# A change to a kernel

A Trainium2 kernel in raw Bass. Each change is traced through the code before it is run; then its result is given, and at the end why.

## The inputs

From the reference program:

~~~python
kernel_name = 'mk_xattn_ffn_d1_seqx_r4_bff9a6'
~~~

The reference program's inputs, by name, type and shape:

~~~text
x: float32 [8, 112, 256]
ctx_1024: float32 [8, 375, 256]
mask_Bx1xSxS2_ff0: float32 [8, 1, 112, 375]
L0_xattn_wo_w: float32 [256, 256]
L0_xattn_wo_b: float32 [256]
L0_ffn_gw: float32 [256, 32]
L0_ffn_gb: float32 [32]
L0_ffn_w1: float32 [32, 256, 128]
L0_ffn_b1: float32 [32, 128]
L0_ffn_w3: float32 [32, 256, 128]
L0_ffn_b3: float32 [32, 128]
L0_ffn_w2: float32 [32, 128, 256]
L0_ffn_b2: float32 [32, 256]
L0_ffn_sw1: float32 [256, 256]
L0_ffn_sb1: float32 [256]
L0_ffn_sw3: float32 [256, 256]
L0_ffn_sb3: float32 [256]
L0_ffn_sw2: float32 [256, 256]
L0_ffn_sb2: float32 [256]
~~~

## The kernel

This version passes the check below. Parts that the changes do not touch are left out, as marked.

~~~python
from contextlib import ExitStack
import concourse.bass as bass
from concourse import mybir
ALU = mybir.AluOpType
# ... lines 5 to 11 stand in the diff
TOPK = 4
KEEP_GROUPS = 4
GROUPS = 8
EPS = 1e-5
BIG = 3.0e38
def xattn_moe_kernel(nc, x, ctx, mask, wo_w, wo_b, gw, gb, w1, b1, w3, b3, w2, b2,
                     sw1, sb1, sw3, sb3, sw2, sb2, out):
    B, S, D = x.shape
# ... lines 20 to 22 left out
    KP = SK // KT
    DH = D // HEADS
    DK = D // P
    E, _, INTER = w1.shape
    VC = 32
    NSH = sw1.shape[1] // INTER
    NE = E + NSH
    GE = E // GROUPS
    T = B * S
    NCH = 2
    CB = B // NCH
    CT = CB * S
# ... lines 35 to 38 left out
    RING = 2 * HPQ
# ... lines 40 to 48 left out
    def closing(p):
        b, r = p // QPB, p % QPB
        if p < NQ and r < 3 and b + 1 < B:
            return [(("k0", "k1", "q")[r], b + 1)]
        if p < NQ and r == 3 and b:
# ... lines 54 to 60 stand in the diff
        def sem(name):
# ... lines 62 to 77 stand in the diff
        stats = sb("stats", [S, B, 6])
        mv = sb("mv", [S, B, 2])
# ... lines 80 to 86 stand in the diff
        bias_in = sem("bias_in")
        wo_in = sem("wo_in")
        ctx_in = [sem("ctx_in0"), sem("ctx_in1")]
        mask_in = [sem("mask_in0"), sem("mask_in1")]
        ident_zero = sem("ident_zero")
        ident_ok = sem("ident_ok")
# ... lines 93 to 100 left out
        dve_step2 = sem("dve_step2")
# ... lines 102 to 113 left out
        att_ok = sem("att_ok")
        projected = sem("projected")
        prj_ok = sem("prj_ok")
        x2_ok = sem("x2_ok")
# ... lines 118 to 130 stand in the diff
            kT = sba("kT", [P, 2, DK, SK])
            qT = sba("qT", [P, 2, DK, 2, S])
            half = sba("half", [P, 2])
            z = sba("z", [S, RING, SK])
# ... lines 135 to 142 left out
            def _(sp):
                def load_context(b):
                    sp.dma_start(ctx_sb[:, b % 2], ctx[b].rearrange("(t p) d -> p t d", p=KP)).then_inc(ctx_in[b % 2], 16)
                def load_mask(b):
                    sp.dma_start(mask_sb[:, b % 2], mask[b, 0]).then_inc(mask_in[b % 2], 16)
                sp.dma_start(x_sb[:, 0, :], x[0]).then_inc(x0_in, 16)
                load_context(0)
                load_mask(0)
                sp.dma_start(x_sb[:, 1:B, :], x[1:B].rearrange("b s d -> s b d")).then_inc(x_in, 16)
                load_context(1)
                load_mask(1)
                sp.dma_start(b1r[0:NSH, :], sb1.rearrange("(t p) -> t p", p=P)).then_inc(bias_in, 16)
                sp.dma_start(b1r[NSH:NE, :], b1).then_inc(bias_in, 16)
                sp.dma_start(b3r[0:NSH, :], sb3.rearrange("(t p) -> t p", p=P)).then_inc(bias_in, 16)
                sp.dma_start(b3r[NSH:NE, :], b3).then_inc(bias_in, 16)
                sp.dma_start(wo_raw[:], wo_w.rearrange("(t p) d -> p t d", p=P)).then_inc(wo_in, 16)
                sp.dma_start(wob[:], wo_b.rearrange("(o d) -> o d", o=1).to_broadcast([S, D])).then_inc(const_in, 16)
                sp.dma_start(gw_sb[:], gw.rearrange("(t p) e -> p t e", p=P)).then_inc(const_in, 16)
                sp.dma_start(gb_sb[:], gb.rearrange("(o d) -> o d", o=1).to_broadcast([S, E])).then_inc(const_in, 16)
# ... lines 162 to 176 stand in the diff
                pool.wait_ge(ident_zero, 1)
# ... lines 178 to 183 stand in the diff
                pool.wait_ge(ones_ok, 1)
                def values(b):
                    pool.wait_ge(ctx_in[b % 2], 16 * (b // 2 + 1))
# ... lines 187 to 190 left out
                for p in range(NQ):
                    for j in POOL_HEADS:
                        n = HPQ * p + j
                        pool.wait_ge(masked, n + 1)
                        pool.tensor_scalar(z[:, n % RING, :], z[:, n % RING, :], zmax[:, n % RING:n % RING + 1], None,
                                           ALU.subtract).then_inc(by_pool, 1)
# ... lines 197 to 201 left out
            def _(pe):
# ... lines 203 to 211 left out
                def turn_keys(b, t):
# ... lines 213 to 215 left out
                    for c in range(KT):
                        ins = nc.tensor.transpose(bank[:, c * KP:(c + 1) * KP], ctx_sb[:, b % 2, c, t * P:(t + 1) * P],
                                                  ident[0:KP, 0:KP])
                    ins.then_inc(ring_full, 1)
                def turn_queries(b):
                    bank = bank_of(("q", b))
                    pe.wait_ge(q_ok, b + 1)
                    for t in range(DK):
                        ins = nc.tensor.transpose(bank[:, t * S:(t + 1) * S], normed[:, b, t * P:(t + 1) * P],
                                                  ident[0:S, 0:S])
                    ins.then_inc(ring_full, 1)
                def turn_att(b):
                    bank = bank_of(("ctxT", b))
                    pe.wait_ge(att_ok, 2 * b + 2)
                    for k in range(DK):
                        ins = nc.tensor.transpose(bank[:, k * S:(k + 1) * S], att[:, k * P:(k + 1) * P], ident[0:S, 0:S])
# ... lines 232 to 397 left out
            def _(dve):
# ... lines 399 to 461 left out
                for b in range(1, B):
                    ins = nc.vector.bn_stats(stats[:, b, :], x_sb[:, b, :])
                then_wait(ins)
                variances(1, B)
                for p in range(NQ + 1):
# ... lines 467 to 473 left out
                    if p == 0:
                        dve.wait_ge(bias_T, 1)
                        nc.vector.tensor_copy(b1T[:], ps[:, AUX_BANK, 0:NE]).then_inc(bias_copied, 1)
                        nc.vector.tensor_copy(b3T[:], ps[:, AUX_BANK, P:P + NE]).then_inc(bias_copied, 1)
                    if p == 1:
                        dve.wait_ge(bias_T, 2)
                        nc.vector.tensor_copy(woT[:].rearrange("p k d -> p (k d)"), ps[:, AUX_BANK, :]).then_inc(wo_copied, 1)
# ... lines 481 to 487 left out
                for b in range(B - 1):
                    normalise(b, x2, xn_ok)
                residual(B - 1)
# ... lines 491 to 541 stand in the diff
            pmax = sbe("pmax", [S, B * GROUPS, 2])
            pmin = sbe("pmin", [S, B * GROUPS, 2])
            top1 = sbe("top1", [S, B * GROUPS])
            lowm = sbe("lowm", [S, B * GROUPS])
            highm = sbe("highm", [S, B * GROUPS])
            top2 = sbe("top2", [S, B * GROUPS])
            gs = sbe("gs", [S, B, GROUPS])
            keep = sbe("keep", [S, B, GROUPS])
            keepm = sbe("keepm", [S, B, GROUPS])
            msc = sbe("msc", [S, B, E])
            sel = sbe("sel", [S, B, E])
            best = sbe("best", [S, B, 8])
            above = sbe("above", [S, B, E])
            equal = sbe("equal", [S, B, E])
            n_above = sbe("n_above", [S, B])
            prefix = sbe("prefix", [S, B, E])
# ... lines 558 to 616 stand in the diff
                    pe.wait_ge(xn_ok, CB * (c + 1))
                    for k in range(DK):
                        for b in range(CB):
                            ins = nc.tensor.transpose(ps[:, 2 * c + k, b * S:(b + 1) * S],
                                                      normed[:, c * CB + b, k * P:(k + 1) * P], ident[0:S, 0:S])
                        ins.then_inc(xT_full, 1)
                for b in range(B):
                    if b % CB == 0:
                        pe.wait_ge(xf_by_act, b // CB + 1)
                        pe.wait_ge(xf_by_dve, b // CB + 1)
                    for k in range(DK):
# ... lines 628 to 758 stand in the diff
                def chained(ins):
# ... lines 760 to 824 stand in the diff
                    chained(ins)
                    lim = best[:, :, count - 1:count].to_broadcast([S, B, width])
                    ab, eq, pf = above[:, :, 0:width], equal[:, :, 0:width], prefix
                    if width != E:
                        ab = above[:].rearrange("s b e -> s (b e)")[:, 0:B * width].rearrange("s (b w) -> s b w", w=width)
                        eq = equal[:].rearrange("s b e -> s (b e)")[:, 0:B * width].rearrange("s (b w) -> s b w", w=width)
                    pf = prefix[:].rearrange("s b e -> s (b e)")[:, 0:B * width]
                    TT(ab, values, lim, ALU.is_gt)
                    chained(TT(eq, values, lim, ALU.is_equal))
                    nc.vector.tensor_reduce(n_above[:], ab, AX.X, ALU.add)
# ... lines 835 to 892 stand in the diff
def kernel(**inputs):
    import numpy as _np
    import concourse.bacc as _bacc
# ... lines 896 to 903 left out
    shape = inputs["x"].shape
# ... lines 905 to 908 left out
~~~

## The check

Each version is built for the chip and then run in the instruction-level simulator with its race detector on. The run must end, and the outputs must be finite and agree with the reference within bounds. A version can fail by a data race, a semaphore race, a deadlock, NaN or inf, wrong values, a read of memory that it has not written, or a refusal by the build. The simulator fills memory that was never written with NaN and refuses most reads of bytes that still belong to an earlier tile. The race detector takes semaphore waits and drains, with what follows from them, as order. Queue order serves between TensorE's matmuls and transposes, except in the row-tile case below; on another engine it does not order a compute instruction's write after an earlier compute instruction's read, whatever the distance. It also counts as data races, when nothing orders them, two engines on one PSUM bank and 32-partition quadrant, reads included; two matmuls from different row tiles of one tiling mode into one bank and quadrant; and two Pool instructions in which different Q7 cores both read or both write the same 16 partitions, the cores being counted from each operand's start partition. A wait on an engine's compute instruction covers its earlier compute instructions. Most reads of SBUF or PSUM bytes last written under another tensor's name are refused, padding included.

## Change 1, to the kernel above

~~~diff
--- before.py
+++ after.py
@@ -5,7 +5,8 @@
 ACT = mybir.ActivationFunctionType
 AX = mybir.AxisListType
 F32 = mybir.dt.float32
-F32R = mybir.dt.float32r
+U32 = mybir.dt.uint32
+I32 = mybir.dt.int32
 P = 128
 BANK = 512
 HEADS = 16
@@ -54,7 +55,11 @@
             return [("ctxT", b - 1)]
         return []
     UNIT = {u: n for n, u in enumerate(ring_units())}
-    scratch = nc.dram_tensor("gate_rows", (E, T), F32, kind="Internal").ap()
+    NBLK = (TOPK * T + E * (P - 1)) // P
+    LIM = -(-T // P)
+    N_ZERO = -(-NBLK // 4)
+    xs = nc.dram_tensor("expert_rows", (NBLK * P, D), F32, kind="Internal").ap()
+    ys = nc.dram_tensor("expert_out", (NBLK * P, D), F32, kind="Internal").ap()
     with ExitStack() as st:
         def sb(name, shape, dt=F32):
             return st.enter_context(nc.sbuf_tensor(name, shape, dt))
@@ -62,16 +67,10 @@
             return st.enter_context(nc.semaphore(name))
         ps = st.enter_context(nc.psum_tensor("ps", [P, 8, BANK], F32))
         ident = sb("ident", [P, P])
-        x_sb = sb("x_sb", [S, B, D])
         normed = sb("normed", [S, B, D])
         x2 = sb("x2", [S, B, D])
-        wo_raw = sb("wo_raw", [P, DK, D])
-        woT = sb("woT", [P, DK, D])
-        wob = sb("wob", [S, D])
         gw_sb = sb("gw_sb", [P, DK, E])
         gb_sb = sb("gb_sb", [S, E])
-        b1r = sb("b1r", [NE, P])
-        b3r = sb("b3r", [NE, P])
         b1T = sb("b1T", [P, NE])
         b3T = sb("b3T", [P, NE])
         b2a = sb("b2a", [NE, D])
@@ -80,7 +79,11 @@
         veps = sb("veps", [S, B])
         std = sb("std", [S, B])
         rstd = sb("rstd", [S, B])
-        wr = sb("wr", [P, 2, 3, D])
+        w13 = sb("w13", [P, DK, E, 2 * INTER])
+        w2s = sb("w2s", [P, E, D])
+        sw13 = sb("sw13", [P, DK, NSH, 2 * INTER])
+        sw2s = sb("sw2s", [P, NSH, D])
+        zero = sb("zero", [P, 4 * D])
         x0_in = sem("x0_in")
         x_in = sem("x_in")
         const_in = sem("const_in")
@@ -118,13 +121,18 @@
         var_ok = sem("var_ok")
         std_ok = sem("std_ok")
         xn_ok = sem("xn_ok")
-        def waits_apart(eng, *waits):
-            values = [eng.to_reg(v) for _, v in waits]
-            eng.wait_ge(ident_ok, 1)
-            for (s, _), v in zip(waits, values):
-                eng.wait_ge(s, v)
+        zero_ok = sem("zero_ok")
+        xs_zero = sem("xs_zero")
+        shared_in = sem("shared_in")
+        weights_in = sem("weights_in")
         S_BANK, T_BANK, SUM_BANK, AUX_BANK = 0, HPQ, HPQ + 2, HPQ + 3
         def attention(block, sba):
+            x_sb = sba("x_sb", [S, B, D])
+            wo_raw = sba("wo_raw", [P, DK, D])
+            woT = sba("woT", [P, DK, D])
+            wob = sba("wob", [S, D])
+            b1r = sba("b1r", [NE, P])
+            b3r = sba("b3r", [NE, P])
             ctx_sb = sba("ctx_sb", [KP, 2, KT, D])
             mask_sb = sba("mask_sb", [S, 2, SK])
             vaug = sba("vaug", [KP, 2, KT, HEADS, VC])
@@ -162,15 +170,35 @@
                 sp.wait_ge(b2_zero, 1)
                 sp.dma_start(b2a[0:E, :], b2).then_inc(const_in, 16)
                 sp.dma_start(b2a[E:E + 1, :], sb2.rearrange("(o d) -> o d", o=1)).then_inc(const_in, 16)
-                for slot in range(2):
-                    cols = slice(slot * INTER, (slot + 1) * INTER)
-                    load_expert(sp, slot, sw1[:, cols], sw3[:, cols], sw2[cols, :])
+                def load_shared():
+                    for which, w in ((0, sw1), (1, sw3)):
+                        for k in range(DK):
+                            sp.dma_start(sw13[:, k, :, which * INTER:(which + 1) * INTER],
+                                         w.rearrange("(k p) (t i) -> k p t i", p=P, i=INTER)[k]).then_inc(shared_in, 16)
+                    sp.dma_start(sw2s[:], sw2.rearrange("(t p) d -> p t d", p=P)).then_inc(shared_in, 16)
+                def load_weights(n):
+                    if n < 2 * DK:
+                        which, k = n // DK, n % DK
+                        sp.dma_start(w13[:, k, :, which * INTER:(which + 1) * INTER],
+                                     (w1, w3)[which].rearrange("e (k p) i -> k p e i", p=P)[k]).then_inc(weights_in, 16)
+                    else:
+                        half = slice((n - 2 * DK) * E // 2, (n - 2 * DK + 1) * E // 2)
+                        sp.dma_start(w2s[:, half, :], w2[half].rearrange("e i d -> i e d")).then_inc(weights_in, 16)
+                def clear_rows(n):
+                    deep = min(4, NBLK - 4 * n)
+                    sp.dma_start(xs[4 * n * P:(4 * n + deep) * P, :].rearrange("(p r) d -> p (r d)", p=P),
+                                 zero[:, 0:deep * D]).then_inc(xs_zero, 16)
+                load_shared()
+                sp.wait_ge(zero_ok, 1)
                 for b in range(2, B):
                     sp.wait_ge(ring_full, UNIT["k1", b - 2] + 1)
                     sp.wait_ge(values_ok, b - 1)
                     load_context(b)
                     sp.wait_ge(masked, HEADS * (b - 1))
                     load_mask(b)
+                    load_weights(b - 2)
+                    for n in range(N_ZERO * (b - 2) // (B - 2), N_ZERO * (b - 1) // (B - 2)):
+                        clear_rows(n)
             @block.gpsimd
             def _(pool):
                 pool.memset(ident[:], 0.0).then_inc(ident_zero, 1)
@@ -178,6 +206,7 @@
                 pool.affine_select(out=ident[:], in_=ident[:], compare_op=ALU.not_equal, fill=1.0, base=0,
                                    pattern=[[-1, P]], channel_multiplier=1).then_inc(ident_ok, 1)
                 pool.memset(b2a[:], 0.0).then_inc(b2_zero, 1)
+                pool.memset(zero[:], 0.0).then_inc(zero_ok, 1)
                 pool.memset(vaug[:], 0.0).then_inc(values_zero, 1)
                 pool.wait_ge(values_zero, 1)
                 pool.memset(vaug[:, :, :, :, DH:DH + 1].rearrange("p a t h c -> p (a t h) c"), 1.0).then_inc(ones_ok, 1)
@@ -491,51 +520,53 @@
                 variances(B - 1, B)
                 inverses(B - 1, B, 4)
                 normalise(B - 1, x2, xn_ok)
-        w_in = [sem("w_in0"), sem("w_in1")]
-        gate_in = [sem("gate_in0"), sem("gate_in1")]
-        gate_out = sem("gate_out")
+        gate_step = dve_step2
+        scale_in = sem("scale_in")
         xT_full = sem("xT_full")
         xf_by_act = sem("xf_by_act")
         xf_by_dve = sem("xf_by_dve")
-        xhi_ok = sem("xhi_ok")
-        xlo_ok = sem("xlo_ok")
         logits_ok = sem("logits_ok")
         lmax_ok = sem("lmax_ok")
         probs_ok = sem("probs_ok")
-        cw_ok = sem("cw_ok")
-        cw_turned = sem("cw_turned")
-        cwT_ok = sem("cwT_ok")
         const_ok = sem("const_ok")
-        whi_up = sem("whi_up")
-        wlo_up = sem("wlo_up")
-        whi_down = sem("whi_down")
-        wlo_down = sem("wlo_down")
+        ones_ok2 = sem("ones_ok2")
         h1_full = sem("h1_full")
         h3_full = sem("h3_full")
         silu_ok = sem("silu_ok")
-        gated = sem("gated")
+        hs_ok = sem("hs_ok")
+        sel_ok = sem("sel_ok")
+        cw_ok = sem("cw_ok")
+        ranked = sem("ranked")
+        counted = sem("counted")
+        cw_turned = sem("cw_turned")
+        cwT_ok = sem("cwT_ok")
+        shared_done = sem("shared_done")
+        acc_ok = sem("acc_ok")
+        slots_ok = sem("slots_ok")
+        table_ok = sem("table_ok")
+        scattered = sem("scattered")
+        xg_in = [sem(f"xg_in{q}") for q in range(4)]
+        xg_turned = sem("xg_turned")
+        xgT_ok = sem("xgT_ok")
+        up_done = sem("up_done")
+        biased = sem("biased")
+        silued = sem("silued")
         h_ok = sem("h_ok")
-        hhi_ok = sem("hhi_ok")
-        hlo_ok = sem("hlo_ok")
+        h_turned = sem("h_turned")
+        hT_ok = sem("hT_ok")
         down_done = sem("down_done")
-        y_by_act = sem("y_by_act")
-        y_by_dve = sem("y_by_dve")
-        y_turned = sem("y_turned")
-        out_ok = sem("out_ok")
+        y_ok = sem("y_ok")
+        y_sent = [sem(f"y_sent{q}") for q in range(4)]
+        rows_in = [sem(f"rows_in{b}") for b in range(B)]
+        summed = sem("summed")
         out_sent = sem("out_sent")
-        def load_expert(sp, slot, a1, a3, a2):
-            sp.dma_start(wr[:, slot, 0:DK, 0:INTER], a1.rearrange("(k p) i -> p k i", p=P)).then_inc(w_in[slot], 16)
-            sp.dma_start(wr[:, slot, 0:DK, INTER:D], a3.rearrange("(k p) i -> p k i", p=P)).then_inc(w_in[slot], 16)
-            sp.dma_start(wr[:, slot, DK, :], a2).then_inc(w_in[slot], 16)
         def experts(block, sbe):
+            b13 = sbe("b13", [P, E, 2 * INTER])
             xf = sbe("xf", [P, DK, T])
-            xhi = sbe("xhi", [P, DK, T], F32R)
-            xlo = sbe("xlo", [P, DK, T], F32R)
-            whi = sbe("whi", [P, 2, 3, D], F32R)
-            wlo = sbe("wlo", [P, 2, 3, D], F32R)
+            ones = sbe("ones", [S, P])
+            earlier = sbe("earlier", [S, S])
             lg = sbe("lg", [S, B, E])
             lmax = sbe("lmax", [S, B])
-            ld = sbe("ld", [S, B, E])
             ex = sbe("ex", [S, B, E])
             esum = sbe("esum", [S, B])
             sc = sbe("sc", [S, B, E])
@@ -558,59 +589,77 @@
             restart = sbe("restart", [S, B, E])
             restart_g = sbe("restart_g", [S, B, GROUPS])
             cw = sbe("cw", [S, B, NE])
-            cwT = sbe("cwT", [NE, T])
-            we = sbe("we", [P, 2, T])
-            sil = sbe("sil", [P, 2, CT])
-            tg = sbe("tg", [P, 2, CT])
-            hf = sbe("hf", [P, 2, CT])
-            hhi = sbe("hhi", [P, 2, CT], F32R)
-            hlo = sbe("hlo", [P, 2, CT], F32R)
-            yT = sbe("yT", [P, DK, T])
-            o_sb = sbe("o_sb", [S, B, D])
-            def up_ps(which, par):
-                return ps[:, 2 * par + which, 0:CT]
-            def y_ps(k, c):
-                return ps[:, 4 + 2 * k + c, 0:CT]
-            NU = 2 * NE
-            NPAIR = NE // 2
+            count1 = sbe("count1", [P, NBLK])
+            full = sbe("full", [P, LIM])
+            over = sbe("over", [P, E, LIM])
+            blocks = sbe("blocks", [P, E])
+            ends = sbe("ends", [P, E])
+            base1 = sbe("base1", [P, E])
+            key = sbe("key", [S, B, E])
+            mine = sbe("mine", [S, B, E])
+            slots = sbe("slots", [S, B, TOPK], U32)
+            gate = sbe("gate", [S, B, TOPK])
+            owner = sbe("owner", [1, NBLK])
+            owner_i = sbe("owner_i", [1, NBLK], I32)
+            hs = sbe("hs", [P, NSH, T])
+            xg = sbe("xg", [P, 4, D])
+            xgT = sbe("xgT", [P, 4, DK, P])
+            hb = sbe("hb", [P, 2, 2 * INTER])
+            sg = sbe("sg", [P, 2, INTER])
+            hh = sbe("hh", [P, 2, INTER])
+            hT = sbe("hT", [P, 4, P])
+            y_sb = sbe("y_sb", [P, 4, D])
+            rows = b13[0:S]
+            sil = xg[:].rearrange("p q d -> p (q d)")[:, 0:2 * CT].rearrange("p (u c) -> p u c", u=2)
+            cwT = xgT[0:NE].rearrange("p q k s -> p (q k s)")[:, 0:T]
+            T_BANKS, U_BANKS, H_BANK, Y_BANKS = (4, 5), (6, 7), 0, (2, 3)
             @block.sync
             def _(sp):
-                def gate_row(e, slot):
-                    sp.dma_start(we[:, slot, :], scratch[bass.ds(e, 1), :].to_broadcast([P, T])).then_inc(gate_in[slot], 16)
-                def weights(place, slot):
-                    for q in (whi_up, wlo_up, whi_down, wlo_down):
-                        sp.wait_ge(q, place - 1)
-                    e = place - NSH
-                    load_expert(sp, slot, one(w1, e), one(w3, e), one(w2, e))
-                def one(w, e):
-                    return w[bass.ds(e, 1), :, :].rearrange("o a b -> (o a) b")
-                for slot in range(2):
-                    weights(NSH + slot, slot)
-                for c in range(NCH):
-                    sp.wait_ge(cwT_ok, c + 1)
-                    sp.dma_start(scratch[:, c * CT:(c + 1) * CT], cwT[0:E, c * CT:(c + 1) * CT]).then_inc(gate_out, 16)
-                sp.wait_ge(gate_out, 16 * NCH)
-                gate_row(0, 0)
-                gate_row(1, 1)
-                with sp.Fori(2, NPAIR) as i:
-                    for slot in range(2):
-                        place = 2 * i + slot
-                        weights(place, slot)
-                        sp.wait_ge(gated, 2 * (place - 3))
-                        gate_row(place - NSH, slot)
-                for q in range(B // 2):
-                    sp.wait_ge(out_ok, 2 * q + 2)
-                    sp.dma_start(out[2 * q:2 * q + 2].rearrange("b s d -> s b d"),
-                                 o_sb[:, 2 * q:2 * q + 2, :]).then_inc(out_sent, 16)
-                sp.wait_ge(out_sent, 16 * (B // 2))
+                sp.dma_start(b13[:, :, 0:INTER], b1.rearrange("(o e) i -> o e i", o=1).to_broadcast([P, E, INTER])).then_inc(scale_in, 16)
+                sp.dma_start(b13[:, :, INTER:2 * INTER], b3.rearrange("(o e) i -> o e i", o=1).to_broadcast([P, E, INTER])).then_inc(scale_in, 16)
+                def load(j):
+                    if j >= 4:
+                        sp.wait_ge(xg_turned, j - 3)
+                    sp.dma_start(xg[:, j % 4, :], xs[P * j:P * (j + 1), :]).then_inc(xg_in[j % 4], 16)
+                def store(j):
+                    sp.wait_ge(y_ok, j + 1)
+                    sp.dma_start(ys[P * j:P * (j + 1), :], y_sb[:, j % 4, :]).then_inc(y_sent[j % 4], 16)
+                sp.wait_ge(scattered, 16 * B * TOPK)
+                for j in range(NBLK):
+                    load(j)
+                    if j >= 6:
+                        store(j - 6)
+                for j in range(NBLK - 6, NBLK):
+                    store(j)
+                for b in range(B):
+                    sp.wait_ge(summed, b + 1)
+                    sp.dma_start(out[b], x2[:, b, :]).then_inc(out_sent, 16)
+                sp.wait_ge(out_sent, 16 * B)
             @block.gpsimd
             def _(pool):
                 pool.memset(restart[:], 1.0).then_inc(const_ok, 1)
                 pool.memset(restart_g[:], 1.0).then_inc(const_ok, 1)
                 pool.memset(cw[:], 1.0).then_inc(const_ok, 1)
+                pool.memset(ones[:], 1.0).then_inc(ones_ok2, 1)
                 pool.wait_ge(const_ok, 3)
                 pool.memset(restart[:, :, 0:1], 0.0).then_inc(const_ok, 1)
                 pool.memset(restart_g[:, :, 0:1], 0.0).then_inc(const_ok, 1)
+                pool.wait_ge(ones_ok2, 1)
+                pool.affine_select(out=earlier[:], in_=ones[:, 0:S], compare_op=ALU.is_gt, fill=0.0, base=0,
+                                   pattern=[[1, S]], channel_multiplier=-1).then_inc(ones_ok2, 1)
+                pool.wait_ge(slots_ok, 1)
+                pool.wait_ge(xs_zero, 16 * N_ZERO)
+                for b in range(B):
+                    for r in range(TOPK):
+                        pool.indirect_dma_start(xs, bass.IndirectOffsetOnAxis(ap=slots[:, b, r:r + 1], axis=0),
+                                                normed[:, b, :], None).then_inc(scattered, 16)
+                for q in range(4):
+                    pool.wait_ge(y_sent[q], 16 * len(range(q, NBLK, 4)))
+                for b in range(B):
+                    for r in range(TOPK):
+                        pool.indirect_dma_start(rows[:, TOPK * b + r, :], None, ys,
+                                                bass.IndirectOffsetOnAxis(ap=slots[:, b, r:r + 1], axis=0)
+                                                ).then_inc(rows_in[b], 16)
             @block.tensor
             def _(pe):
                 for c in range(NCH):
@@ -628,131 +677,119 @@
                         ins = nc.tensor.matmul(ps[0:S, 4, b * E:(b + 1) * E], xf[:, k, b * S:(b + 1) * S],
                                                gw_sb[:, k, :], start=(k == 0), stop=(k == DK - 1))
                 ins.then_inc(logits_ok, 1)
-                pe.wait_ge(xhi_ok, 2 * NCH)
-                pe.wait_ge(xlo_ok, 2 * NCH)
-                def up(u, e, slot, c):
-                    if c == 0:
-                        pe.wait_ge(whi_up, e + 1)
-                        pe.wait_ge(wlo_up, e + 1)
-                    par = c
-                    for which, full, read in ((0, h1_full, silu_ok), (1, h3_full, h_ok)):
-                        if u is not None:
+                def shared_up(u):
+                    t, c = u // NCH, u % NCH
+                    for which, full_, read in ((0, h1_full, silu_ok), (1, h3_full, hs_ok)):
+                        if u >= 2:
                             pe.wait_ge(read, u - 1)
-                        n = 0
-                        cols = slice(which * INTER, (which + 1) * INTER)
                         for k in range(DK):
-                            toks = slice(c * CT, (c + 1) * CT)
-                            for wt, xt in ((whi, xhi), (whi, xlo), (wlo, xhi)):
-                                ins = nc.tensor.matmul(up_ps(which, par), wt[:, slot, k, cols], xt[:, k, toks],
-                                                       start=(n == 0), stop=(n == 3 * DK - 1))
-                                n += 1
-                        ins.then_inc(full, 1)
-                def down(u, e, slot, c, first=False, last=False):
-                    if c == 0:
-                        pe.wait_ge(whi_down, e + 1)
-                        pe.wait_ge(wlo_down, e + 1)
-                    pe.wait_ge(hhi_ok, u + 1)
-                    order = [(whi, hhi, k) for k in range(DK)] + [(wlo, hhi, k) for k in range(DK)]
-                    order += [(whi, hlo, k) for k in range(DK)]
-                    for n, (wt, ht, k) in enumerate(order):
-                        if n == 2 * DK:
-                            pe.wait_ge(hlo_ok, u + 1)
-                        ins = nc.tensor.matmul(y_ps(k, c), wt[:, slot, DK, k * P:(k + 1) * P], ht[:, c, :],
-                                               start=first and n < DK, stop=last and n >= 2 * DK, skip_group_check=True)
-                    ins.then_inc(down_done, 1)
-                up(None, 0, 0, 0)
-                up(None, 0, 0, 1)
-                down(0, 0, 0, 0, first=True)
-                up(2, 1, 1, 0)
-                down(1, 0, 0, 1, first=True)
-                up(3, 1, 1, 1)
-                down(2, 1, 1, 0)
+                            ins = nc.tensor.matmul(ps[:, 2 * (u % 2) + which, 0:CT],
+                                                   sw13[:, k, t, which * INTER:(which + 1) * INTER],
+                                                   xf[:, k, c * CT:(c + 1) * CT], start=(k == 0), stop=(k == DK - 1))
+                        ins.then_inc(full_, 1)
+                pe.wait_ge(shared_in, 16 * 5)
+                for u in range(2 * NSH):
+                    shared_up(u)
+                pe.wait_ge(sel_ok, 1)
+                pe.wait_ge(ones_ok2, 2)
+                nc.tensor.matmul(ps[0:S, 5, 0:B * E], earlier[:], sel[:].rearrange("s b e -> s (b e)"), start=True, stop=True)
+                for b in range(B - 1):
+                    ins = nc.tensor.matmul(ps[0:S, 5, (b + 1) * E:B * E].rearrange("s (b e) -> s b e", e=E), ones[:, 0:S],
+                                           sel[:, b:b + 1, :].to_broadcast([S, B - 1 - b, E]), start=False,
+                                           stop=True, skip_group_check=True)
+                ins.then_inc(ranked, 1)
+                for b in range(B):
+                    ins = nc.tensor.matmul(ps[:, 6, 0:E], ones[:], sel[:, b, :], start=(b == 0), stop=(b == B - 1))
+                ins.then_inc(counted, 1)
                 pe.wait_ge(cw_ok, 1)
-                pe.wait_ge(silu_ok, 3)
-                pe.wait_ge(h_ok, 3)
-                for c in range(NCH):
-                    for b in range(CB):
-                        ins = nc.tensor.transpose(ps[0:NE, c, b * S:(b + 1) * S], cw[:, c * CB + b, :],
-                                                  ident[0:S, 0:S])
-                    ins.then_inc(cw_turned, 1)
-                for c in range(NCH):
-                    pe.wait_ge(cwT_ok, c + 1)
+                for b in range(B):
+                    ins = nc.tensor.transpose(ps[0:NE, (4, 7)[b // CB], (b % CB) * S:(b % CB + 1) * S], cw[:, b, :], ident[0:S, 0:S])
+                    if b % CB == CB - 1:
+                        ins.then_inc(cw_turned, 1)
+                pe.wait_ge(hs_ok, 2 * NSH)
+                for b in range(B):
+                    zb = ps[0:S, b // 2, (b % 2) * D:(b % 2 + 1) * D]
+                    toks = slice(b * S, (b + 1) * S)
+                    for t in range(NSH):
+                        nc.tensor.matmul(zb, hs[:, t, toks], sw2s[:, t, :], start=(t == 0), stop=False)
+                    if b % CB == 0:
+                        pe.wait_ge(cwT_ok, b // CB + 1)
+                    nc.tensor.matmul(zb, cwT[:, toks], b2a[:], start=False, stop=True).then_inc(shared_done, 1)
+                own = {}
+                def turn_rows(j):
+                    pe.wait_ge(xg_in[j % 4], 16 * (j // 4 + 1))
+                    if j >= 2:
+                        pe.wait_ge(xgT_ok, j - 1)
                     for k in range(DK):
-                        nc.tensor.matmul(y_ps(k, c), b2a[:, k * P:(k + 1) * P], cwT[:, c * CT:(c + 1) * CT],
-                                         start=False, stop=False, skip_group_check=True)
-                with pe.Fori(1, NPAIR) as i:
-                    up(4 * i, 2 * i, 0, 0)
-                    down(4 * i - 1, 2 * i - 1, 1, 1)
-                    up(4 * i + 1, 2 * i, 0, 1)
-                    down(4 * i, 2 * i, 0, 0)
-                    up(4 * i + 2, 2 * i + 1, 1, 0)
-                    down(4 * i + 1, 2 * i, 0, 1)
-                    up(4 * i + 3, 2 * i + 1, 1, 1)
-                    down(4 * i + 2, 2 * i + 1, 1, 0)
-                down(NU - 1, NE - 1, 1, 1, last=True)
-                for b in range(B):
-                    c = b // CB
-                    if b % CB == 0:
-                        pe.wait_ge(y_by_act, c + 1)
-                        pe.wait_ge(y_by_dve, c + 1)
+                        ins = nc.tensor.transpose(ps[:, T_BANKS[j % 2], k * P:(k + 1) * P], xg[:, j % 4, k * P:(k + 1) * P], ident[:])
+                    ins.then_inc(xg_turned, 1)
+                def up(j):
+                    pe.wait_ge(xgT_ok, j + 1)
+                    if j >= 2:
+                        pe.wait_ge(biased, j - 1)
                     for k in range(DK):
-                        ins = nc.tensor.transpose(ps[0:S, b // 2, (b % 2) * D + k * P:(b % 2) * D + (k + 1) * P],
-                                                  yT[:, k, b * S:(b + 1) * S], ident[:])
-                    ins.then_inc(y_turned, 1)
+                        ins = nc.tensor.matmul(ps[:, U_BANKS[j % 2], 0:2 * INTER], xgT[:, j % 4, k, :],
+                                               w13[:, k, bass.ds(own[j], 1), :].rearrange("p o c -> p (o c)"),
+                                               start=(k == 0), stop=(k == DK - 1))
+                    ins.then_inc(up_done, 1)
+                def turn_h(j):
+                    pe.wait_ge(h_ok, j + 1)
+                    if j >= 2:
+                        pe.wait_ge(hT_ok, j - 1)
+                    nc.tensor.transpose(ps[:, H_BANK + j % 2, 0:P], hh[:, j % 2, :], ident[:]).then_inc(h_turned, 1)
+                def down(j):
+                    pe.wait_ge(hT_ok, j + 1)
+                    if j >= 2:
+                        pe.wait_ge(y_ok, j - 1)
+                    nc.tensor.matmul(ps[:, Y_BANKS[j % 2], 0:D], hT[:, j % 4, :],
+                                     w2s[:, bass.ds(own[j], 1), :].rearrange("p o c -> p (o c)"),
+                                     start=True, stop=True).then_inc(down_done, 1)
+                pe.wait_ge(table_ok, 1)
+                pe.wait_ge(acc_ok, B)
+                pe.wait_ge(cwT_ok, NCH)
+                pe.wait_ge(weights_in, 16 * 6)
+                turn_rows(0)
+                turn_rows(1)
+                for j in range(NBLK + 2):
+                    if j < NBLK:
+                        own[j] = pe.value_load(owner_i[0:1, j:j + 1], min_val=0, max_val=E - 1)
+                        up(j)
+                    if 1 <= j <= NBLK:
+                        turn_h(j - 1)
+                    if j + 2 < NBLK:
+                        turn_rows(j + 2)
+                    if j >= 2:
+                        down(j - 2)
             @block.scalar
             def _(act):
                 for c in range(NCH):
                     act.wait_ge(xT_full, DK * c + 1)
                     nc.scalar.copy(xf[:, 0, c * CT:(c + 1) * CT], ps[:, DK * c, 0:CT]).then_inc(xf_by_act, 1)
-                for n in range(2 * NCH):
-                    c, k = n // DK, n % DK
-                    act.wait_ge(xf_by_act if k == 0 else xf_by_dve, c + 1)
-                    nc.scalar.copy(xhi[:, k, c * CT:(c + 1) * CT], xf[:, k, c * CT:(c + 1) * CT]).then_inc(xhi_ok, 1)
-                def split_hi_up(e, slot, n):
-                    act.wait_ge(w_in[slot], 48 * (n + 1))
-                    if e is not None:
-                        act.wait_ge(h3_full, 2 * e - 2)
-                        act.wait_ge(wlo_up, e - 1)
-                    nc.scalar.copy(whi[:, slot, 0:DK].rearrange("p k d -> p (k d)"),
-                                   wr[:, slot, 0:DK].rearrange("p k d -> p (k d)")).then_inc(whi_up, 1)
-                def split_hi_down(e, slot):
-                    if e is not None:
-                        act.wait_ge(down_done, 2 * e - 2)
-                        act.wait_ge(wlo_down, e - 1)
-                    nc.scalar.copy(whi[:, slot, DK], wr[:, slot, DK]).then_inc(whi_down, 1)
-                for slot in range(2):
-                    split_hi_up(None, slot, 0)
-                    split_hi_down(None, slot)
                 act.wait_ge(lmax_ok, 1)
-                nc.scalar.activation(ex[:], ld[:], ACT.Exp).then_inc(probs_ok, 1)
-                def silu(u, e, c):
-                    waits_apart(act, (h1_full, u + 1))
-                    nc.scalar.activation(sil[:, c, :], up_ps(0, c), ACT.Silu,
-                                         bias=b1T[:, bass.ds(e, 1)]).then_inc(silu_ok, 1)
-                def hi(u, c):
-                    act.wait_ge(h_ok, u + 1)
-                    nc.scalar.copy(hhi[:, c, :], hf[:, c, :]).then_inc(hhi_ok, 1)
-                def pair(i, last, first=False):
-                    for s in range(2):
-                        e = 2 * i + s
-                        for c in range(2):
-                            u = 2 * e + c
-                            silu(u, e, c)
-                            if not (s == 0 and first) and not (last and s == 1):
-                                if c == 0:
-                                    split_hi_up(e + 1, 1 - s, i + s)
-                                else:
-                                    split_hi_down(e + 1, 1 - s)
-                            hi(u, c)
-                pair(0, False, True)
-                with act.Fori(1, NPAIR - 1) as i:
-                    pair(i, False)
-                pair(NPAIR - 1, True)
-                for n in range(2 * NCH):
-                    c, k = n // DK, n % DK
-                    if n % 2 == 0:
-                        act.wait_ge(down_done, NU - 1 + c)
-                        nc.scalar.copy(yT[:, k, c * CT:(c + 1) * CT], y_ps(k, c)).then_inc(y_by_act, 1)
+                nc.scalar.activation(ex[:], lg[:], ACT.Exp).then_inc(probs_ok, 1)
+                for u in range(2 * NSH):
+                    act.wait_ge(h1_full, u + 1)
+                    if u >= 2:
+                        act.wait_ge(hs_ok, u - 1)
+                    nc.scalar.activation(sil[:, u % 2, :], ps[:, 2 * (u % 2), 0:CT], ACT.Silu,
+                                         bias=b1T[:, u // NCH:u // NCH + 1]).then_inc(silu_ok, 1)
+                for c in range(NCH):
+                    act.wait_ge(cw_turned, c + 1)
+                    nc.scalar.copy(cwT[:, c * CT:(c + 1) * CT], ps[0:NE, (4, 7)[c], 0:CT]).then_inc(cwT_ok, 1)
+                def copy_rows(j):
+                    act.wait_ge(xg_turned, j + 1)
+                    nc.scalar.copy(xgT[:, j % 4].rearrange("p k s -> p (k s)"), ps[:, T_BANKS[j % 2], 0:D]).then_inc(xgT_ok, 1)
+                copy_rows(0)
+                copy_rows(1)
+                for j in range(NBLK + 1):
+                    if j >= 1:
+                        act.wait_ge(h_turned, j)
+                        nc.scalar.copy(hT[:, (j - 1) % 4, :], ps[:, H_BANK + (j - 1) % 2, 0:P]).then_inc(hT_ok, 1)
+                    if j + 2 < NBLK:
+                        copy_rows(j + 2)
+                    if j < NBLK:
+                        act.wait_ge(biased, j + 1)
+                        nc.scalar.activation(sg[:, j % 2, :], hb[:, j % 2, 0:INTER], ACT.Silu).then_inc(silued, 1)
             @block.vector
             def _(dve):
                 steps = {"n": 0}
@@ -760,65 +797,39 @@
                     steps["n"] += 1
                     ins.then_inc(gate_step, 1)
                     dve.wait_ge(gate_step, steps["n"])
-                gate_step = dve_step2
                 TT = nc.vector.tensor_tensor
+                def over_e(ap, shape):
+                    return ap.unsqueeze(2).to_broadcast(shape)
                 for c in range(NCH):
                     dve.wait_ge(xT_full, DK * c + 2)
                     nc.vector.tensor_copy(xf[:, 1, c * CT:(c + 1) * CT], ps[:, DK * c + 1, 0:CT]).then_inc(xf_by_dve, 1)
-                for n in range(2 * NCH):
-                    c, k = n // DK, n % DK
-                    toks = slice(c * CT, (c + 1) * CT)
-                    dve.wait_ge(xf_by_act if k == 0 else xf_by_dve, c + 1)
-                    dve.wait_ge(xhi_ok, n + 1)
-                    TT(xlo[:, k, toks], xf[:, k, toks], xhi[:, k, toks].bitcast(F32), ALU.subtract).then_inc(xlo_ok, 1)
-                def split_lo(e, slot, ks, hi_made, lo_made):
-                    dve.wait_ge(hi_made, e + 1)
-                    TT(wlo[:, slot, ks].rearrange("p k d -> p (k d)"), wr[:, slot, ks].rearrange("p k d -> p (k d)"),
-                       whi[:, slot, ks].rearrange("p k d -> p (k d)").bitcast(F32), ALU.subtract).then_inc(lo_made, 1)
-                def split_lo_up(e, slot):
-                    split_lo(e, slot, slice(0, DK), whi_up, wlo_up)
-                def split_lo_down(e, slot):
-                    split_lo(e, slot, slice(DK, DK + 1), whi_down, wlo_down)
-                def over(ap, shape):
-                    return ap.unsqueeze(2).to_broadcast(shape)
-                split_lo_up(0, 0)
-                split_lo_down(0, 0)
-                def unit_gate(u, slot, c, i):
+                def shared_h(u):
+                    t, c = u // NCH, u % NCH
+                    dve.wait_ge(h3_full, u + 1)
                     dve.wait_ge(silu_ok, u + 1)
-                    dve.wait_ge(gate_in[slot], 16 * i)
-                    TT(tg[:, c, :], sil[:, c, :], we[:, slot, c * CT:(c + 1) * CT], ALU.mult).then_inc(gated, 1)
-                def unit_h(u, e, c, shared=False):
-                    dve.wait_ge(h3_full, u + 1)
-                    if shared:
-                        dve.wait_ge(silu_ok, u + 1)
-                    else:
-                        dve.wait_ge(gated, u + 1 - 2 * NSH)
-                    nc.vector.scalar_tensor_tensor(hf[:, c, :], up_ps(1, c), b3T[:, bass.ds(e, 1)],
-                                                   (sil if shared else tg)[:, c, :], ALU.add, ALU.mult).then_inc(h_ok, 1)
-                def unit_lo(u, c):
-                    dve.wait_ge(hhi_ok, u + 1)
-                    TT(hlo[:, c, :], hf[:, c, :], hhi[:, c, :].bitcast(F32), ALU.subtract).then_inc(hlo_ok, 1)
+                    nc.vector.scalar_tensor_tensor(hs[:, t, c * CT:(c + 1) * CT], ps[:, 2 * (u % 2) + 1, 0:CT], b3T[:, t:t + 1],
+                                                   sil[:, u % 2, :], ALU.add, ALU.mult).then_inc(hs_ok, 1)
+                chained(nc.vector.memset(over[:, 0:9, :], 1.0))
+                unit = over[:].rearrange("p e l -> p (e l)")[:, 0:NBLK]
+                chained(nc.vector.tensor_tensor_scan(count1[:], unit, unit, 0.0, ALU.mult, ALU.add))
+                chained(nc.vector.tensor_scalar(full[:], count1[:, 0:LIM], -1.0, float(P), ALU.add, ALU.mult))
                 dve.wait_ge(logits_ok, 1)
                 chained(TT(lg[:], ps[0:S, 4, 0:B * E].rearrange("s (b e) -> s b e", e=E),
                            gb_sb[:].unsqueeze(1).to_broadcast([S, B, E]), ALU.add))
                 chained(nc.vector.tensor_reduce(lmax[:], lg[:], AX.X, ALU.max))
-                TT(ld[:], lg[:], over(lmax[:], [S, B, E]), ALU.subtract).then_inc(lmax_ok, 1)
-                split_lo_up(1, 1)
+                TT(lg[:], lg[:], over_e(lmax[:], [S, B, E]), ALU.subtract).then_inc(lmax_ok, 1)
                 dve.wait_ge(probs_ok, 1)
                 chained(nc.vector.tensor_reduce(esum[:], ex[:], AX.X, ALU.add))
                 chained(nc.vector.reciprocal(lmax[:], esum[:]))
-                chained(TT(sc[:], ex[:], over(lmax[:], [S, B, E]), ALU.mult))
-                unit_h(0, 0, 0, True)
+                chained(TT(sc[:], ex[:], over_e(lmax[:], [S, B, E]), ALU.mult))
                 four = sc[:].rearrange("s b (g f) -> s (b g) f", f=GE)
-                nc.vector.tensor_tensor(pmax[:], four[:, :, 0:2], four[:, :, 2:4], ALU.max)
+                TT(pmax[:], four[:, :, 0:2], four[:, :, 2:4], ALU.max)
                 chained(TT(pmin[:], four[:, :, 0:2], four[:, :, 2:4], ALU.min))
                 TT(top1[:], pmax[:, :, 0], pmax[:, :, 1], ALU.max)
                 TT(lowm[:], pmax[:, :, 0], pmax[:, :, 1], ALU.min)
                 chained(TT(highm[:], pmin[:, :, 0], pmin[:, :, 1], ALU.max))
                 chained(TT(top2[:], lowm[:], highm[:], ALU.max))
                 chained(TT(gs[:].rearrange("s b g -> s (b g)"), top1[:], top2[:], ALU.add))
-                unit_lo(0, 0)
-                split_lo_down(1, 1)
                 def choose(chosen, values, width, count, starts):
                     for b in range(B):
                         ins = nc.vector.max(best[:, b, :], values[:, b, :])
@@ -835,58 +846,87 @@
                     chained(nc.vector.tensor_tensor_scan(pf, starts[:].rearrange("s b w -> s (b w)"),
                                                          eq.rearrange("s b w -> s (b w)"), 0.0, ALU.mult, ALU.add))
                     pf3 = pf.rearrange("s (b w) -> s b w", w=width)
-                    chained(TT(pf3, pf3, over(n_above[:], [S, B, width]), ALU.add))
+                    chained(TT(pf3, pf3, over_e(n_above[:], [S, B, width]), ALU.add))
                     chained(nc.vector.scalar_tensor_tensor(eq, pf3, float(count), eq, ALU.is_le, ALU.mult))
-                    chained(TT(chosen, ab, eq, ALU.add))
+                    chosen_by = TT(chosen, ab, eq, ALU.add)
+                    return chosen_by
                 dve.wait_ge(const_ok, 5)
-                unit_h(1, 0, 1, True)
-                choose(keep[:], gs[:], GROUPS, KEEP_GROUPS, restart_g)
-                unit_lo(1, 1)
+                chained(choose(keep[:], gs[:], GROUPS, KEEP_GROUPS, restart_g))
+                shared_h(0)
                 chained(nc.vector.tensor_scalar(keepm[:], keep[:], -1.0, None, ALU.add))
                 k4 = keep[:].rearrange("s b g -> s (b g)").unsqueeze(2).to_broadcast([S, B * GROUPS, GE])
                 km4 = keepm[:].rearrange("s b g -> s (b g)").unsqueeze(2).to_broadcast([S, B * GROUPS, GE])
                 m4 = msc[:].rearrange("s b (g f) -> s (b g) f", f=GE)
                 chained(TT(m4, four, k4, ALU.mult))
                 chained(TT(m4, m4, km4, ALU.add))
-                unit_h(2, 1, 0, True)
-                unit_lo(2, 0)
-                choose(sel[:], msc[:], E, TOPK, restart)
+                shared_h(1)
+                choose(sel[:], msc[:], E, TOPK, restart).then_inc(sel_ok, 1)
+                dve.wait_ge(sel_ok, 1)
                 TT(cw[:, :, 0:E], sc[:], sel[:], ALU.mult).then_inc(cw_ok, 1)
-                unit_h(3, 1, 1, True)
-                split_lo_up(2, 0)
-                for c in range(NCH):
-                    dve.wait_ge(cw_turned, c + 1)
-                    nc.vector.tensor_copy(cwT[:, c * CT:(c + 1) * CT], ps[0:NE, c, 0:CT]).then_inc(cwT_ok, 1)
-                split_lo_down(2, 0)
-                unit_lo(3, 1)
-                def pair(i, last):
-                    for s in range(2):
-                        e = 2 * i + s
-                        for c in range(2):
-                            u = 2 * e + c
-                            unit_gate(u, s, c, i)
-                            unit_h(u, e, c)
-                            if not (last and s == 1):
-                                if c == 0:
-                                    split_lo_up(e + 1, 1 - s)
-                                else:
-                                    split_lo_down(e + 1, 1 - s)
-                            unit_lo(u, c)
-                with dve.Fori(1, NPAIR - 1) as i:
-                    pair(i, False)
-                pair(NPAIR - 1, True)
-                for n in range(2 * NCH):
-                    c, k = n // DK, n % DK
-                    if n % 2 == 1:
-                        dve.wait_ge(down_done, NU - 1 + c)
-                        nc.vector.tensor_copy(yT[:, k, c * CT:(c + 1) * CT], y_ps(k, c)).then_inc(y_by_dve, 1)
+                shared_h(2)
+                shared_h(3)
+                dve.wait_ge(counted, 1)
+                chained(TT(over[:], ps[:, 6, 0:E].unsqueeze(2).to_broadcast([P, E, LIM]),
+                           full[:].unsqueeze(1).to_broadcast([P, E, LIM]), ALU.is_gt))
+                chained(nc.vector.tensor_reduce(blocks[:], over[:], AX.X, ALU.add))
+                chained(nc.vector.memset(base1[:], 1.0))
+                chained(nc.vector.tensor_tensor_scan(ends[:], base1[:], blocks[:], 0.0, ALU.mult, ALU.add))
+                chained(TT(blocks[:], ends[:], blocks[:], ALU.subtract))
+                chained(nc.vector.tensor_scalar(base1[:], blocks[:], float(P), 1.0, ALU.mult, ALU.add))
+                chained(TT(key[:], ps[0:S, 5, 0:B * E].rearrange("s (b e) -> s b e", e=E),
+                           base1[0:S].unsqueeze(1).to_broadcast([S, B, E]), ALU.add))
+                chained(TT(key[:], key[:], sel[:], ALU.mult))
                 for b in range(B):
-                    dve.wait_ge(y_turned, 2 * (b // 2) + 2)
-                    TT(o_sb[:, b, :], ps[0:S, b // 2, (b % 2) * D:(b % 2 + 1) * D], x2[:, b, :], ALU.add).then_inc(out_ok, 1)
-        with ExitStack() as own:
-            attention(own.enter_context(nc.Block()), lambda n, s, d=F32: own.enter_context(nc.sbuf_tensor(n, s, d)))
-        with ExitStack() as own:
-            experts(own.enter_context(nc.Block()), lambda n, s, d=F32: own.enter_context(nc.sbuf_tensor(n, s, d)))
+                    ins = nc.vector.max(best[:, b, :], key[:, b, :])
+                chained(ins)
+                nc.vector.tensor_scalar(slots[:], best[:, :, 0:TOPK], -1.0, None, ALU.add).then_inc(slots_ok, 1)
+                for lo in range(0, NBLK, D * 4 // E):
+                    some = slice(lo, min(lo + D * 4 // E, NBLK))
+                    n = some.stop - lo
+                    passed = y_sb[0:1].rearrange("p q d -> p (q d)")[:, 0:n * E].rearrange("p (j e) -> p j e", e=E)
+                    chained(TT(passed, ends[0:1].unsqueeze(1).to_broadcast([1, n, E]),
+                               count1[0:1, some].unsqueeze(2).to_broadcast([1, n, E]), ALU.is_lt))
+                    chained(nc.vector.tensor_reduce(owner[:, some], passed, AX.X, ALU.add))
+                nc.vector.tensor_scalar(owner_i[:], owner[:], float(E - 1), None, ALU.min).then_inc(table_ok, 1)
+                for r in range(TOPK):
+                    chained(TT(mine[:], key[:], best[:, :, r:r + 1].to_broadcast([S, B, E]), ALU.is_equal))
+                    chained(TT(mine[:], mine[:], cw[:, :, 0:E], ALU.mult))
+                    chained(nc.vector.tensor_reduce(gate[:, :, r], mine[:], AX.X, ALU.add))
+                for b in range(B):
+                    dve.wait_ge(shared_done, 2 * (b // 2) + 2)
+                    TT(x2[:, b, :], ps[0:S, b // 2, (b % 2) * D:(b % 2 + 1) * D], x2[:, b, :], ALU.add).then_inc(acc_ok, 1)
+                def copy_y(j):
+                    dve.wait_ge(down_done, j + 1)
+                    if j >= 4:
+                        dve.wait_ge(y_sent[j % 4], 16 * (j // 4))
+                    nc.vector.tensor_copy(y_sb[:, j % 4, :], ps[:, Y_BANKS[j % 2], 0:D]).then_inc(y_ok, 1)
+                dve.wait_ge(table_ok, 1)
+                dve.wait_ge(scale_in, 16 * 2)
+                for j in range(NBLK + 3):
+                    if j < NBLK:
+                        e = dve.value_load(owner_i[0:1, j:j + 1], min_val=0, max_val=E - 1)
+                        dve.wait_ge(up_done, j + 1)
+                        TT(hb[:, j % 2, :], ps[:, U_BANKS[j % 2], 0:2 * INTER],
+                           b13[:, bass.ds(e, 1), :].rearrange("p o c -> p (o c)"), ALU.add).then_inc(biased, 1)
+                    if j >= 3:
+                        copy_y(j - 3)
+                    if j < NBLK:
+                        dve.wait_ge(silued, j + 1)
+                        TT(hh[:, j % 2, :], hb[:, j % 2, INTER:2 * INTER], sg[:, j % 2, :], ALU.mult).then_inc(h_ok, 1)
+                for b in range(B):
+                    dve.wait_ge(rows_in[b], 16 * TOPK)
+                    if b == 0:
+                        dve.wait_ge(acc_ok, B)
+                    for r in range(TOPK):
+                        ins = nc.vector.scalar_tensor_tensor(x2[:, b, :], rows[:, TOPK * b + r, :], gate[:, b, r:r + 1],
+                                                             x2[:, b, :], ALU.mult, ALU.add)
+                        if r < TOPK - 1:
+                            chained(ins)
+                    ins.then_inc(summed, 1)
+        with ExitStack() as own_tiles:
+            attention(own_tiles.enter_context(nc.Block()), lambda n, s, d=F32: own_tiles.enter_context(nc.sbuf_tensor(n, s, d)))
+        with ExitStack() as own_tiles:
+            experts(own_tiles.enter_context(nc.Block()), lambda n, s, d=F32: own_tiles.enter_context(nc.sbuf_tensor(n, s, d)))
 _INS = ["x", "ctx_1024", "mask_Bx1xSxS2_ff0", "L0_xattn_wo_w", "L0_xattn_wo_b", "L0_ffn_gw", "L0_ffn_gb",
         "L0_ffn_w1", "L0_ffn_b1", "L0_ffn_w3", "L0_ffn_b3", "L0_ffn_w2", "L0_ffn_b2", "L0_ffn_sw1",
         "L0_ffn_sb1", "L0_ffn_sw3", "L0_ffn_sb3", "L0_ffn_sw2", "L0_ffn_sb2"]
~~~

### Trace

1. The hunks, in order.
- Dtypes: `F32R` goes; `U32` and `I32` arrive.
- DRAM: `scratch` is replaced by `xs` and `ys`, each `(NBLK * P, D)`.
- SBUF: `x_sb`, `wo_raw`, `woT`, `wob`, `b1r`, `b3r` move into `attention`. New persistent tiles are `w13`, `w2s`, `sw13`, `sw2s`, `zero`.
- Semaphores: `zero_ok`, `xs_zero`, `shared_in`, `weights_in` are new; `waits_apart` goes.
- Attention SP: `load_shared`, `load_weights`, `clear_rows`. Pool: memset of `zero`.
- Experts: new semaphores and tiles, the aliases `rows`, `sil`, `cwT`, and banks T (4,5), U (6,7), H (0,1), Y (2,3).
- All five engine bodies become a sorted dispatch: rank, scatter to `xs`, per-block FFN, `ys`, gather.

2. Sizes. `16 * 5` on `shared_in` equals 2·DK+1, so DK=2 and D=256. `16 * 6` on `weights_in` equals B−2 loads, so B=8, and 2·DK+2=6 pieces agrees. `GE` pairs `0:2`, `2:4` give GE=4 and E=32. INTER=128 and NSH=2. The memset `over[:, 0:9, :]` must cover NBLK elements with 9·LIM. T=1024 gives NBLK=63 and LIM=8 (72 covered), but CT=512. T=768 gives NBLK=55 and LIM=6, only 54. T=512 gives 47 against 36. `cwT` needs T≤1024. T=1024, S=128 fits, as does T=800 to 896: S=100 gives NBLK=56, LIM=7, 63 covered. S=128 serves as the working figure; if T were smaller, the scan would read unwritten `over`.

3. Space. Persistent: `w13` 64 KiB, `w2s` 32, `sw13` 4, `sw2s` 2, `zero` 4, `normed` and `x2` 16, small tiles about 3, so 125 KiB. Experts: `b13` 32, `xf` 8, `hs` 8, `xg`/`xgT`/`y_sb` 12, `hb`/`sg`/`hh`/`hT` 6, `ones`/`earlier` 1, about twelve `[S,B,E]` tiles at 1 KiB, smaller ones about 4. That is about 83 KiB, a total near 208 KiB. The Trainium skill, "SBUF — State Buffer", gives about 208 KiB usable. In bytes, the printed persistent tiles are ident 512, normed and x2 16384, gw 256, gb 128, b1T and b3T 272, b2a 1024, stats/mv/veps/std/rstd 352, weights and zero 108544, together 127472. Experts: b13 32768, xf and hs 16384, ones and earlier 1024, ten `[S,B,E]` tiles (lg, ex, sc, msc, sel, above, equal, prefix, restart, key) plus mine 11264, pmax and pmin 1024, top1/lowm/highm/top2/gs/keep/keepm/best/restart_g 2304, cw 1088, count1/over/full/blocks/ends/base1 1692, slots/gate 256, owner 504, small 96, xg/xgT/y_sb 12288, hb/sg/hh/hT 6144, together 86836. The sum is 214308 against about 212,800, over by about 1.4 KiB at S=128. The exact usable limit is unprinted; a smaller S removes the excess. This stays open as a possible refusal.

4. `gate_step = dve_step2`. The counter `steps` restarts at 0. The passing code made the same alias, so any use of `dve_step2` in attention is unchanged; those lines are left out.

5. Gating on VectorE. `TT(lg, lg, lmax, subtract)` follows a chained reduce that read `lg`, so it is ordered. `reciprocal(lmax, esum)` writes `lmax` after that subtraction read it; `probs_ok` follows `lmax_ok`, which closes it. `over` is rewritten after the scan, behind a chain. `choose` second call rewrites `best`, `ab`, `eq` after the first call's last op, which is now wrapped in `chained`.

6. Bank 5. PE writes the ranks into `ps[0:S, 5]` and increments `ranked`; nothing waits on `ranked`. VectorE waits on `counted`, a later PE instruction, which covers the earlier ones. The rank matmuls with `start=False` add onto bits set by the first matmul over all `B*E` columns.

7. Banks 4 and 7. The `cw` transposes follow `cw_ok`, which follows the chained read of the logits in bank 4. ScalarE copies bank 4 after `cw_turned` 1 while PE writes bank 7. `turn_rows(0)` sits behind `cwT_ok >= NCH` and `table_ok`, which covers the reads of banks 5 and 6.

8. Banks 0–3. Does `shared_up(0)` overwrite `xf` sources? The logits loop waited on both `xf_by_*` semaphores for both chunks. u=2 waits `silu_ok>=1` and `hs_ok>=1`. The `zb` matmuls follow `hs_ok>=4`, which follows `silu_ok>=4`. Group b+1 restarts the bank only after group b has ended, so the data stands. VectorE reads bank b//2 after `shared_done >= 2*(b//2)+2`. Block-loop writes follow `acc_ok >= B`.

9. `best` after the second `choose`: rewritten by `max` after many chained steps. `slots` reads `best`; the later uses only read. `tensor_scalar(owner_i, owner)` follows a chained reduce. `passed` in `y_sb` is rewritten after a chained reduce, and `copy_y` comes later.

10. Aliases. `sil` in `xg`: `load(0)` waits on `scattered`, after `slots_ok`, which follows `shared_h(3)` on VectorE. `cwT` in `xgT`: `copy_rows(0)` waits `xg_turned>=1`, a PE instruction after the `zb` matmuls. `rows` in `b13`: the gathers wait on all `y_sent`, after the last `y_ok`, after the last bias read. `rows` index 4b+r tops out at 31, inside E=32.

11. Block loop, ScalarE write of `sg[j%2]`. The earlier reader is `hh(j-2)` on VectorE. ScalarE waits `biased >= j+1`, a later VectorE instruction, so it is covered. `xgT[j%4]` at `copy_rows(j)`: `turn_rows(j)` follows `up(j-2)` on PE. `hT[(j)%4]`: `turn_h(j)` is in trip j+1, `down(j-4)` in trip j−2. Both close.

12. VectorE write of `hb[j%2]` at trip j. The readers are ScalarE silu(j−2), covered by `silued >= j` waited in trip j−1, and VectorE's own `hh(j-2)`. Is that write-after-read ordered? `up_done >= j+1` covers `turn_h(j-2)` in PE trip j−1, which waited `h_ok >= j-1`. At j=2, `up(2)` follows `turn_h(0)` with `h_ok>=1`. Closed. `hh[j%2]` against `turn_h(j-2)`: the same `up_done` wait covers it. The read of `hb` by `hh(j)` follows `silued`, after `biased`.

13. Deadlock. SP issues `load(j)` then `store(j-6)`. `copy_y(j)` needs `store(j-4)`, issued after `load(j+2)`, which needs `turn_rows(j-2)`; that is early. `load(j)` follows `store(j-7)`, needing `copy_y(j-7)` in VectorE trip j−4, which needs `up(j-4)` and `down(j-7)`, PE trips j−4 and j−5. PE needs `load(j)` in trip j−2. No cycle. `down(j-2)` in PE trip j waits `copy_y(j-4)` in VectorE trip j−1, needing `up(j-1)`. `xg_in` and `y_sent` are per slot, with one DMA in flight each.

14. Values. `base1` = 128·start+1; `key` = rank+base1; `slots` = key−1. `owner(j)` counts ends < j+1, clamped to 31. `earlier[p,s]` keeps s−p>0. All `xs` rows are zeroed before the scatter through `xs_zero`; N_ZERO=16 clears are spread fully over six trips. The final `x2` update is chained and waits on `acc_ok`.

15. PE makes 63 `value_load` calls in unrolled code; the Trainium skill does not say how registers are freed.

16. Weighing. No unordered access or cycle appears in the printed lines. The riskiest access is the `hb` rewrite, closed by `dve.wait_ge(up_done, j + 1)`. The open risks are at build time: SBUF sits at the limit by step 3, and the register count is unknown. The heavy aliasing of `rows`, `sil`, `cwT`, `passed` shows a layout fitted to the limit, and the sum depends on S. A pass is the narrow forecast, with refusal next.

Verdict before the run: it passes the check (chance of passing: 50 in 100).

### Result

The version passed the check. It also gave the right result on a Trainium2 chip.

## Why change 1 passed

A near version failed with a data race:

~~~text
PsumBankConflict: PSUM bank conflict (core 0): DVE READ(ps) and the earlier PE WRITE(ps) both use PSUM bank 0, partitions 0-31, and nothing orders them: the earlier instruction is PE instruction #1120 and engine DVE is only synchronized with PE instructions through #1118.
Prior Instruction I-3266 :  PE Matmult out=[dt.float32@ps_set+256:[[4096, 112], [1, 256]]] in=[dt.float32@sw2s_set+256:[[512, 128], [1, 256]], dt.float32@hs_set+1008:[[1792, 128], [1, 112]]] start_tensor_calc=False stop_tensor_calc=False tile_size=(128, 128) tile_position=(0, 0) 
[cut]
~~~

From that version to this one:

~~~diff
--- before.py
+++ after.py
@@ -894,5 +894,5 @@
                     chained(nc.vector.tensor_reduce(gate[:, :, r], mine[:], AX.X, ALU.add))
                 for b in range(B):
-                    dve.wait_ge(shared_done, b + 1)
+                    dve.wait_ge(shared_done, 2 * (b // 2) + 2)
                     TT(x2[:, b, :], ps[0:S, b // 2, (b % 2) * D:(b % 2 + 1) * D], x2[:, b, :], ALU.add).then_inc(acc_ok, 1)
                 def copy_y(j):
~~~

The tightest place is the shared-expert sum. `zb = ps[0:S, b // 2, (b % 2) * D:(b % 2 + 1) * D]` puts two batches in one bank, in disjoint columns, and each batch's closing matmul increments `shared_done` once.

The rule is in the message and in the Trainium skill, "PSUM — Partial Sum Buffer": two engines must not use one bank and quadrant unordered, even at different columns. The page says the chip then raises `PSUM_COLLISION`, and the reader mostly gets wrong data.

The near version waited `shared_done >= b + 1`. For b=0 that is 1, so VectorE could read columns 0 to 255 of bank 0 while TensorE still wrote batch 1 into columns 256 to 511. The message names that write. I-3266 has output offset 256, `sw2s` offset 256 (t=1) and `hs` offset 1008 = 896 + 112 (t=1, b=1). VectorE was synchronized only through #1118, likely batch 0's closing matmul, while the write is #1120.

This version waits `2 * (b // 2) + 2`, giving 2, 2, 4, 4, 6, 6, 8, 8. Both groups of a bank end before either half is read, and TensorE is by then in another bank. Later TensorE writes to banks 0 to 3 sit behind `pe.wait_ge(acc_ok, B)`. The near version on a chip: not run.

The trace in hindsight. Step 8 decided it, closing banks 0 to 3 with `shared_done >= 2*(b//2)+2`. Step 16 nevertheless ranked the `hb` rewrite riskiest.

Steps 2 and 3 rested on the guess S=128. The message shows S=112 and T=896 (`hs` stride 1792), so NBLK=59 and LIM=7, and 63 elements cover the scan.

Step 14, "N_ZERO=16": it is 15. Step 15, "63 `value_load` calls": it is 59.

Step 3's 214308 bytes becomes 212016 at S=112, under about 212,800 by about 800. The build settles the space and register doubts. Step 4 rested on left-out lines; the run showed no fault there.

To carry over. When several matmul groups share one PSUM bank in different columns, check that the reader's wait count covers the last TensorE write into that bank and quadrant that does not itself wait for the reader, not only the write of the columns it reads.
